# A change to a kernel

A Trainium2 kernel in Tile for eight cores. Each change is traced through the code before it is run; then its result is given, and at the end why.

## The inputs

From the reference program:

~~~python
kernel_name = 'mk_seq_postln_d1_jaxref_r8_45a0e1'
~~~

The reference program's inputs, by name, type and shape, before any split over the cores:

~~~text
L0_attn_x: bfloat16 [2, 1024, 128]
L0_attn_w_qkv: bfloat16 [128, 384]
L0_attn_q_scale: bfloat16 [8]
L0_attn_k_scale: bfloat16 [8]
L0_attn_w_proj: bfloat16 [128, 128]
L0_attn_b_proj: bfloat16 [128]
L0_ffn_w1_w: bfloat16 [512, 128]
L0_ffn_w1_s: bfloat16 [512]
L0_ffn_w2_w: bfloat16 [512, 128]
L0_ffn_w2_s: bfloat16 [512]
L0_ffn_h1_w: bfloat16 [512, 512]
L0_ffn_h1_s: bfloat16 [512]
L0_ffn_h2_w: bfloat16 [512, 512]
L0_ffn_h2_s: bfloat16 [512]
L0_ffn_w3_w: bfloat16 [128, 512]
L0_ffn_w3_s: bfloat16 [128]
~~~

## The kernel

This version passes the check below.

~~~python
from contextlib import ExitStack
import numpy as np
import ml_dtypes
import concourse.bass as bass
from concourse import mybir
BF = mybir.dt.bfloat16
F32 = mybir.dt.float32
ACT = mybir.ActivationFunctionType
ALU = mybir.AluOpType
ET = mybir.EngineType
N = 1024
C = 128
G8 = [list(range(8))]
SAFE = 15.0
LNEXP = "natural_log_exp_and_others"
def input_shard_spec():
    return {"L0_attn_x": ("core_a", ("core_b", "hbm"), None)}
def _consts():
    bf = ml_dtypes.bfloat16
    p = np.arange(128)
    freqs = 1.0 / 1250 ** (np.arange(4, dtype=np.float32) / 4)
    cols = np.arange(N)
    blk, r = cols // 256, cols % 256
    tok = blk * 256 + 2 * (r % 128) + r // 128
    ang = np.outer(freqs[p % 4], tok.astype(np.float32)).astype(np.float32)
    cos = np.cos(ang)
    sin = np.sin(ang) * np.where((p % 8) < 4, -1.0, 1.0)[:, None]
    rope = np.stack([cos.reshape(128, 4, 256), sin.reshape(128, 4, 256)], axis=2)
    onesbd = np.zeros((128, 4, 32))
    for j in range(4):
        onesbd[:, j, 8 * j:8 * j + 8] = 1
    mask = ((p[:, None] % 32) // 8 == np.arange(4)[None, :]).astype(np.float32)
    second = np.concatenate([onesbd.reshape(128, 128), mask], axis=1)
    return rope.astype(bf), second.astype(bf)
def kernel(tc, ins, outs):
    nc = tc.nc
    x = ins["L0_attn_x"]
    out = outs[0]
    rope_np, second_np = _consts()
    rope_d = nc.inline_tensor(rope_np, "rope_tab")
    second_d = nc.inline_tensor(second_np, "second_tab")
    with (
        tc.tile_pool(name="const", bufs=1) as cp,
        tc.tile_pool(name="work", bufs=2) as wp,
        tc.tile_pool(name="psM", bufs=1, space=bass.MemoryType.PSUM) as psM,
        tc.manual_schedule(engines={ET.PE, ET.Activation, ET.DVE, ET.SP}),
    ):
        grp = nc.sync.snap(nc.sync.partition_id() % 4)
        xown = cp.tile([128, 2, C], BF, name="xown")
        nc.scalar.dma_start(out=xown[:], in_=x[0, :, :].rearrange("(p j) f -> p j f", j=2))
        wqkv = cp.tile([128, 384], BF, name="wqkv")
        nc.scalar.dma_start(out=wqkv[:], in_=ins["L0_attn_w_qkv"][:, :])
        qks = cp.tile([8, 2], BF, name="qks")
        nc.scalar.dma_start(out=qks[:, 0:1], in_=ins["L0_attn_q_scale"][:].unsqueeze(1))
        nc.scalar.dma_start(out=qks[:, 1:2], in_=ins["L0_attn_k_scale"][:].unsqueeze(1))
        nc.scalar.preload_act_table_set(LNEXP)
        rope = cp.tile([128, 2, 256], BF, name="rope")
        nc.sync.dma_start(out=rope[:], in_=rope_d[:, bass.ds(grp, 1), :, :].squeeze(1))
        second = cp.tile([128, 132], BF, name="second")
        nc.sync.dma_start(out=second[:], in_=second_d[:, :])
        onesbd = second[:, 0:128].rearrange("p (j m) -> p j m", j=4)
        mask = second[:, 128:132]
        identt = cp.tile([128, 128], BF, name="identt")
        ident = identt[:]
        nc.gpsimd.memset(ident.bitcast(mybir.dt.uint32), 0)
        nc.gpsimd.affine_select(out=ident, in_=ident, compare_op=ALU.not_equal, fill=1.0, base=0,
                                pattern=[[-1, 128]], channel_multiplier=1)
        blk1 = cp.tile([128, 16, 8], BF, name="blk1")
        nc.gpsimd.memset(blk1[:], 1.0)
        nc.gpsimd.affine_select(out=blk1[:], in_=blk1[:], compare_op=ALU.is_ge, fill=0.0, base=0,
                                pattern=[[-8, 16], [0, 8]], channel_multiplier=1)
        nc.gpsimd.affine_select(out=blk1[:], in_=blk1[:], compare_op=ALU.is_ge, fill=0.0, base=7,
                                pattern=[[8, 16], [0, 8]], channel_multiplier=-1)
        blockones = blk1[:].rearrange("p b d -> p (b d)")
        sel = cp.tile([8, 2, 16, 8], BF, name="sel")
        nc.gpsimd.tensor_copy(out=sel[:, 0], in_=ident[0:8, 0:8].unsqueeze(1).broadcast_to([8, 16, 8]))
        for h in range(2):
            src = ident[0:8, 4 - 4 * h:8 - 4 * h].unsqueeze(1).broadcast_to([8, 16, 4])
            nc.gpsimd.tensor_copy(out=sel[:, 1, :, 4 * h:4 * h + 4], in_=src)
        vbd = cp.tile([128, 8, 544], BF, name="vbd")
        nc.gpsimd.memset(vbd[:].bitcast(mybir.dt.uint32), 0)
        qrow = cp.tile([1, 2, 2, 4], BF, name="qrow")
        for i, nm in enumerate(("L0_attn_q_scale", "L0_attn_k_scale")):
            nc.sync.dma_start(out=qrow[:, i].rearrange("o h d -> o (h d)"), in_=ins[nm][None, :])
        qsqr = cp.tile([1, 2, 2, 4], F32, name="qsqr")
        nc.gpsimd.tensor_tensor(out=qsqr[:], in0=qrow[:], in1=qrow[:], op=ALU.mult)
        qpr = cp.tile([1, 2, 2, 4], F32, name="qpr")
        nc.gpsimd.tensor_tensor(out=qpr[:], in0=qsqr[:, 0].unsqueeze(2).broadcast_to([1, 2, 2, 4]),
                                in1=qsqr[:, 1].unsqueeze(1).broadcast_to([1, 2, 2, 4]), op=ALU.mult)
        qm1 = cp.tile([1, 1], F32, name="qm1")
        flag = cp.tile([1, 1], mybir.dt.int32, name="flag")
        zero = cp.tile([128, 512], BF, name="zero")
        nc.vector.memset(zero[:], 0.0)
        epsq = cp.tile([128, 1], F32, name="epsq")
        nc.vector.memset(epsq[:], 1e-6)
        epsl = cp.tile([128, 1], F32, name="epsl")
        nc.vector.memset(epsl[:], 1e-5)
        ones1 = cp.tile([1, 128], BF, name="ones1")
        nc.vector.memset(ones1[:], 1.0)
        vpid = nc.vector.partition_id()
        base = vpid // 4 * 4
        slots = [nc.vector.snap(base + (vpid + i) % 4) for i in range(1, 4)]
        def vslot(kt):
            return (vbd[:, kt, :].rearrange("p (j c) -> p j c", j=4)[:, :, 0:128]
                    .rearrange("p j (g m) -> p j g m", m=32)[:, :, :, 0:8])
        def warm(n, cols=512):
            pw = psM.tile([128, 512], F32, name="pw", tag="m")
            for i in range(n):
                nc.tensor.matmul(pw[:, 0:cols], lhsT=zero[:, 0:128], rhs=zero[:, 0:cols], start=True, stop=True)
        kmine = cp.tile([128, 256], BF, name="kmine")
        vmine = cp.tile([128, 2, 128], BF, name="vmine")
        kev = cp.tile([128, 8, 256], BF, name="kev")
        vev = cp.tile([128, 8, 256], BF, name="vev")
        kT = cp.tile([128, 3, 256], BF, name="kT")
        qbd = cp.tile([128, 4, 256], BF, name="qbd")
        xT = cp.tile([128, 256], BF, name="xT")
        scal = cp.tile([128, 2, 2], F32, name="scal")
        psI_cm = tc.tile_pool(name="psI", bufs=1, space=bass.MemoryType.PSUM)
        psI = psI_cm.__enter__()
        pk = psI.tile([128, 512], F32, name="pk")
        pq = psI.tile([128, 512], F32, name="pq")
        pv0 = psI.tile([128, 256], F32, name="pv0")
        pmk = psI.tile([128, 256], F32, name="pmk")
        pmq = psI.tile([128, 256], F32, name="pmq")
        psc = psI.tile([128, 4], F32, name="psc")
        warm(5)
        pt = psM.tile([128, 256], BF, name="pt", tag="m")
        for j in range(2):
            nc.tensor.transpose(pt[:, j * 128:(j + 1) * 128], xown[:, j, :], ident)
        nc.vector.tensor_copy(out=xT[:], in_=pt[:])
        wsw = cp.tile([128, 256], BF, name="wsw")
        wv = wqkv[:, 0:256].rearrange("p (h t d) -> p h t d", t=2, d=4)
        wd = wsw[:].rearrange("p (h t d) -> p h t d", t=2, d=4)
        for t in range(2):
            nc.vector.tensor_copy(out=wd[:, :, t, :], in_=wv[:, :, 1 - t, :])
        nc.tensor.matmul(pk[:, 0:256], lhsT=wqkv[:, 128:256], rhs=xT[:], start=True, stop=True)
        for j in range(2):
            nc.tensor.matmul(pv0[:, j * 128:(j + 1) * 128], lhsT=xT[:, j * 128:(j + 1) * 128],
                             rhs=wqkv[:, 256:384], start=True, stop=True)
        nc.tensor.matmul(pq[:, 0:256], lhsT=wqkv[:, 0:128], rhs=xT[:], start=True, stop=True)
        nc.tensor.matmul(pk[:, 256:512], lhsT=wsw[:, 128:256], rhs=xT[:], start=True, stop=True)
        nc.tensor.matmul(pq[:, 256:512], lhsT=wsw[:, 0:128], rhs=xT[:], start=True, stop=True)
        for s in range(2):
            nc.tensor.matmul(psc[:, 2 * s:2 * s + 2], lhsT=sel[:, s].rearrange("d r e -> d (r e)"), rhs=qks[:],
                             start=True, stop=True)
        nc.vector.tensor_copy(out=vmine[:].rearrange("p j f -> p (j f)"), in_=pv0[:])
        for kt in range(2):
            nc.vector.tensor_copy(out=vslot(kt), in_=vmine[:, kt, :].rearrange("p (g j m) -> p j g m", g=4, j=4))
        nc.vector.tensor_copy(out=scal[:], in_=psc[:].rearrange("p (s a) -> p s a", s=2))
        def sc(i, s):
            return scal[:, s, i:i + 1]
        def wt(nm, dt=BF):
            return wp.tile([128, 256], dt, name=nm)
        sqk, sqq, t1k, t2k, t1q, t2q = (wt(n) for n in ("sqk", "sqq", "t1k", "t2k", "t1q", "t2q"))
        a1q, a2q, uk, uq, rsk, rsq, qn = (wt(n) for n in ("a1q", "a2q", "uk", "uq", "rsk", "rsq", "qn"))
        lnk, lnq = wt("lnk", F32), wt("lnq", F32)
        nc.scalar.activation(out=sqk[:], in_=pk[:, 0:256], func=ACT.Square)
        nc.scalar.activation(out=sqq[:], in_=pq[:, 0:256], func=ACT.Square)
        nc.tensor.matmul(pmk[:], lhsT=blockones, rhs=sqk[:], start=True, stop=True)
        nc.tensor.matmul(pmq[:], lhsT=blockones, rhs=sqq[:], start=True, stop=True)
        warm(4)
        nc.scalar.activation(out=lnk[:], in_=pmk[:], func=ACT.Ln, scale=0.125, bias=epsq[:])
        nc.scalar.activation(out=a1q[:], in_=pq[:, 0:256], func=ACT.Copy, scale=sc(0, 0))
        nc.scalar.activation(out=rsk[:], in_=lnk[:], func=ACT.Exp, scale=-0.5)
        nc.scalar.activation(out=a2q[:], in_=pq[:, 256:512], func=ACT.Copy, scale=sc(0, 1))
        nc.scalar.activation(out=lnq[:], in_=pmq[:], func=ACT.Ln, scale=0.125, bias=epsq[:])
        nc.scalar.activation(out=rsq[:], in_=lnq[:], func=ACT.Exp, scale=-0.5)
        def tt(o, a, b, op=ALU.mult):
            nc.vector.tensor_tensor(out=o[:], in0=a[:], in1=b[:], op=op)
        for i, t in enumerate((t1k, t2k)):
            nc.vector.scalar_tensor_tensor(out=t[:], in0=pk[:, 256 * i:256 * i + 256], scalar=sc(1, i),
                                           in1=rope[:, i, :], op0=ALU.mult, op1=ALU.mult)
        nc.vector.tensor_reduce(out=qm1[:], in_=qpr[:], axis=mybir.AxisListType.XYZ, op=ALU.max)
        nc.vector.tensor_tensor(out=t1q[:], in0=a1q[:], in1=rope[:, 0, :], op=ALU.mult)
        tt(uk, t1k, t2k, ALU.add)
        nc.vector.tensor_scalar(out=flag[:], in0=qm1[:], scalar1=SAFE * SAFE, scalar2=None, op0=ALU.is_le)
        nc.vector.tensor_tensor(out=t2q[:], in0=a2q[:], in1=rope[:, 1, :], op=ALU.mult)
        tt(kmine, uk, rsk)
        tt(uq, t1q, t2q, ALU.add)
        tt(qn, uq, rsq)
        for j in range(4):
            nc.vector.tensor_scalar(out=qbd[:, j, :], in0=qn[:], scalar1=mask[:, j:j + 1], scalar2=None, op0=ALU.mult)
        psI_cm.__exit__(None, None, None)
        with tc.collective(replica_groups=G8, shared_outs=[vev[:], kev[:]], sems=2) as cc:
            cc.remote_dma_broadcast_einops(vev[:], vmine[:].rearrange("p j f -> p (j f)"), remote_sem=cc.sems[0],
                                           repeat="R p f -> S p R f")
            cc.remote_dma_broadcast_einops(kev[:], kmine[:], remote_sem=cc.sems[1], repeat="R p f -> S p R f")
            cc.wait_inc(cc.sems[0], 16, acquire=[vev[:]])
            cc.wait_inc(cc.sems[1], 16, acquire=[kev[:]])
        def load(shape, nm, src, eng=nc.sync):
            t = cp.tile(shape, BF, name=nm)
            eng.dma_start(out=t[:], in_=src)
            return t
        wproj = load([128, C], "wproj", ins["L0_attn_w_proj"][:, :])
        bproj = load([1, C], "bproj", ins["L0_attn_b_proj"][None, :])
        w12 = cp.tile([128, 2, 4, 128], BF, name="w12")
        hh = cp.tile([128, 2, 4, 512], BF, name="hh")
        sraw = cp.tile([128, 4, 4], BF, name="sraw")
        for i, nm in enumerate(("w1", "w2", "h1", "h2")):
            nc.sync.dma_start(out=sraw[:, i, :], in_=ins["L0_ffn_" + nm + "_s"][:].rearrange("(p a) -> p a", a=4))
        s3 = load([128, 1], "s3", ins["L0_ffn_w3_s"][:].unsqueeze(1))
        for i, nm in enumerate(("w1", "w2")):
            nc.sync.dma_start(out=w12[:, i], in_=ins["L0_ffn_" + nm + "_w"][:, :].rearrange("(p a) i -> p a i", a=4))
        for i, nm in enumerate(("h1", "h2")):
            nc.sync.dma_start(out=hh[:, i], in_=ins["L0_ffn_" + nm + "_w"][:, :].rearrange("(p a) i -> p a i", a=4))
        w3 = load([128, 512], "w3", ins["L0_ffn_w3_w"][:, :])
        def attend(slow):
            stack = ExitStack()
            ap_ = stack.enter_context(tc.tile_pool(name="aconst", bufs=1))
            aw = stack.enter_context(tc.tile_pool(name="awork", bufs=2))
            app = stack.enter_context(tc.tile_pool(name="apbuf", bufs=4))
            psS_cm = tc.tile_pool(name="psS", bufs=2, space=bass.MemoryType.PSUM)
            psS = psS_cm.__enter__()
            sf = ap_.tile([128, 4, 4], F32, name="sf")
            s3f = ap_.tile([128, 1], F32, name="s3f")
            w12s = ap_.tile([128, 2, 4, 128], BF, name="w12s")
            hs = ap_.tile([128, 2, 4, 512], BF, name="hs")
            w3s = ap_.tile([128, 512], BF, name="w3s")
            w12T = ap_.tile([128, 2, 4, 128], BF, name="w12T")
            hT = ap_.tile([128, 2, 4, 4, 128], BF, name="hT")
            w3T = ap_.tile([128, 4, 128], BF, name="w3T")
            def wtrans(srcs, dst):
                ptw = psM.tile([128, 1024], BF, name="ptw", tag="m")
                for i, s in enumerate(srcs):
                    nc.tensor.transpose(ptw[:, i * 128:(i + 1) * 128], s, ident)
                nc.vector.tensor_copy(out=dst, in_=ptw[:, 0:128 * len(srcs)])
            def scale_cols(dst, src, s):
                nc.vector.tensor_scalar(out=dst, in0=src, scalar1=s, scalar2=None, op0=ALU.mult)
            def kv_block(i):
                nc.vector.tensor_copy(out=kT[:, i, :], in_=kev[:, bass.ds(slots[i], 1), :].squeeze(1))
                for j in range(2):
                    src = vev[:, bass.ds(slots[i], 1), j * 128:(j + 1) * 128].squeeze(1)
                    nc.vector.tensor_copy(out=vslot(2 * i + 2 + j), in_=src.rearrange("p (g j m) -> p j g m", g=4, j=4))
            def f_scales():
                nc.vector.tensor_copy(out=sf[:], in_=sraw[:])
                nc.vector.tensor_copy(out=s3f[:], in_=s3[:])
                for i in range(2):
                    for a in range(4):
                        scale_cols(w12s[:, i, a, :], w12[:, i, a, :], sf[:, i, a:a + 1])
            def f_w12():
                wtrans([w12s[:, i, a, :] for i in range(2) for a in range(4)],
                       w12T[:].rearrange("p i a m -> p (i a m)"))
            def f_hs(i):
                def f():
                    for a in range(4):
                        scale_cols(hs[:, i, a, :], hh[:, i, a, :], sf[:, 2 + i, a:a + 1])
                return f
            def f_h(i, b):
                def f():
                    wtrans([hs[:, i, a, ib::4] for ib in (2 * b, 2 * b + 1) for a in range(4)],
                           hT[:, i, 2 * b:2 * b + 2].rearrange("p b a m -> p (b a m)"))
                return f
            def f_w3():
                scale_cols(w3s[:], w3[:], s3f[:])
                wtrans([w3s[:, ib::4] for ib in range(4)], w3T[:].rearrange("p a o -> p (a o)"))
            fill = {2: [lambda: kv_block(0), lambda: kv_block(1), lambda: kv_block(2)],
                    6: [f_scales], 7: [f_w12], 8: [f_hs(0)], 9: [f_h(0, 0)], 10: [f_h(0, 1)],
                    11: [f_hs(1)], 12: [f_h(1, 0)], 13: [f_h(1, 1)], 14: [f_w3]}
            pvt = psM.tile([128, 512], F32, name="pvt", tag="pv")
            units = [(kt, hh_, g) for kt in range(8) for hh_ in range(2) for g in range(4)]
            groups = [units[u:u + 3] for u in range(0, 64, 3)]
            NG = len(groups)
            seen = [0] * 4
            def keys(kt, g):
                if kt < 2:
                    return kmine[32 * g:32 * g + 32, kt * 128:(kt + 1) * 128]
                return kT[32 * g:32 * g + 32, (kt - 2) // 2, (kt % 2) * 128:(kt % 2 + 1) * 128]
            if slow:
                sel16 = ap_.tile([16, 16, 128], BF, name="sel16")
                nc.gpsimd.memset(sel16[:], 0.0)
                nc.gpsimd.affine_select(out=sel16[:], in_=sel16[:], compare_op=ALU.not_equal, fill=1.0, base=0,
                                        pattern=[[-1, 16], [0, 128]], channel_multiplier=1)
                neg = ap_.tile([128, 2, 16], BF, name="neg")
                negT = ap_.tile([16, 256], BF, name="negT")
                for i in range(3):
                    kv_block(i)
                for h in range(16):
                    g, j = h // 4, h % 4
                    rows = slice(32 * g, 32 * g + 32)
                    for a in range(2):
                        pM = psS.tile([128, 3, 512], F32, name="pM", tag="S")
                        for b in range(4):
                            kb = kmine[rows, :] if b == 0 else kT[rows, b - 1, :]
                            nc.tensor.matmul(pM[:, b // 2, (b % 2) * 256:(b % 2 + 1) * 256],
                                             lhsT=qbd[rows, j, a * 128:(a + 1) * 128], rhs=kb, start=True, stop=True)
                        nc.vector.tensor_reduce(out=neg[:, a, h:h + 1],
                                                in_=pM[:, 0:2, :], axis=mybir.AxisListType.XY, op=ALU.max)
                for a in range(2):
                    pN = psM.tile([16, 128], BF, name="pN", tag="m")
                    nc.tensor.transpose(pN[:], neg[:, a, :], ident)
                    nc.vector.tensor_scalar(out=negT[:, a * 128:(a + 1) * 128], in0=pN[:], scalar1=-1.0, scalar2=None,
                                            op0=ALU.mult)
                fill.pop(2)
            def scores(gi):
                pS = psS.tile([128, 3, 512], F32, name="pS", tag="S")
                for i, (kt, h2_, g) in enumerate(groups[gi]):
                    nc.tensor.matmul(pS[:, i, :], lhsT=keys(kt, g), rhs=qbd[32 * g:32 * g + 32, 2 * h2_:2 * h2_ + 2, :],
                                     start=True, stop=not slow)
                    for jj in range(2 if slow else 0):
                        nc.tensor.matmul(pS[:, i, jj * 256:(jj + 1) * 256], lhsT=sel16[:, 4 * g + 2 * h2_ + jj, :],
                                         rhs=negT[:], start=False, stop=jj == 1, skip_group_check=True)
                return pS
            def exps(gi, pS):
                n = len(groups[gi])
                P = app.tile([128, 3, 512], BF, name="P")
                nc.scalar.activation(out=P[:, 0:n, :], in_=pS[:, 0:n, :], func=ACT.Exp, scale=float(8 ** -0.5))
                return P
            def values(gi, P):
                for jj in range(2):
                    for which in (1, 0):
                        for i, (kt, h2_, g) in enumerate(groups[gi]):
                            j = 2 * h2_ + jj
                            lhsT = vbd[:, kt, 128 * j + 32 * g:128 * j + 32 * g + 32] if which == 0 else onesbd[:, j, :]
                            nc.tensor.matmul(
                                pvt[32 * g:32 * g + 32, which * 256:(which + 1) * 256], lhsT=lhsT,
                                rhs=P[:, i, jj * 256:(jj + 1) * 256],
                                start=(seen[g] == 0), stop=(seen[g] == 63), skip_group_check=True)
                            seen[g] += 1
            pS = scores(0)
            prev = None
            for gi in range(NG):
                P = exps(gi, pS)
                if gi + 1 < NG:
                    pS = scores(gi + 1)
                if prev is not None:
                    values(gi - 1, prev)
                prev = P
                for f in fill.get(gi, ()):
                    f()
            values(NG - 1, prev)
            psS_cm.__exit__(None, None, None)
            psT_cm = tc.tile_pool(name="psT", bufs=6, space=bass.MemoryType.PSUM)
            psT = psT_cm.__enter__()
            def bank(cols=512):
                return psT.tile([128, cols], F32, name="pT", tag="T")
            def half(a):
                return slice(a * 128, (a + 1) * 128)
            lnd = aw.tile([128, 256], F32, name="lnd")
            rden = aw.tile([128, 256], F32, name="rden")
            aT = aw.tile([128, 256], BF, name="aT")
            py = [bank(128) for _ in range(2)]
            for a in range(2):
                nc.tensor.matmul(py[a][:], lhsT=xT[:, half(a)], rhs=ident, start=True, stop=False)
                nc.tensor.matmul(py[a][:], lhsT=ones1[:], rhs=bproj[:], start=False, stop=False)
            warm(3)
            for a in range(2):
                nc.scalar.activation(out=lnd[:, half(a)], in_=pvt[:, 256 + a * 128:256 + (a + 1) * 128], func=ACT.Ln,
                                     scale=2.0 ** -10)
            for a in range(2):
                nc.scalar.activation(out=rden[:, half(a)], in_=lnd[:, half(a)], func=ACT.Exp, scale=-1.0)
            for a in range(2):
                nc.vector.scalar_tensor_tensor(out=aT[:, half(a)], in0=pvt[:, half(a)], scalar=2.0 ** -10,
                                               in1=rden[:, half(a)], op0=ALU.mult, op1=ALU.mult)
                nc.tensor.matmul(py[a][:], lhsT=aT[:, half(a)], rhs=wproj[:], start=False, stop=True)
            def layernorm(ps, dst):
                st = aw.tile([128, 2, 6], F32, name="st")
                mv = aw.tile([128, 2, 2], F32, name="mv")
                for a in range(2):
                    nc.vector.bn_stats(out=st[:, a, :], in_=ps[a][:])
                for a in range(2):
                    nc.vector.bn_aggr(out=mv[:, a, :], in_=st[:, a, :])
                l = aw.tile([128, 2], F32, name="l")
                nc.scalar.activation(out=l[:], in_=mv[:, :, 1], func=ACT.Ln, bias=epsl[:])
                r = aw.tile([128, 2], F32, name="r")
                nc.scalar.activation(out=r[:], in_=l[:], func=ACT.Exp, scale=-0.5)
                nb = aw.tile([128, 1], F32, name="nb")
                nc.vector.scalar_tensor_tensor(out=nb[:], in0=mv[:, 1, 0:1], scalar=-1.0, in1=r[:, 1:2],
                                               op0=ALU.mult, op1=ALU.mult)
                nc.scalar.activation(out=dst[1], in_=ps[1][:], func=ACT.Identity, scale=r[:, 1:2], bias=nb[:])
                nc.vector.tensor_scalar(out=dst[0], in0=ps[0][:], scalar1=mv[:, 0, 0:1], scalar2=r[:, 0:1],
                                        op0=ALU.subtract, op1=ALU.mult)
            x1 = [aw.tile([128, 128], BF, name=f"x1{a}") for a in range(2)]
            layernorm(py, [t[:] for t in x1])
            nc.scalar.preload_act_table_set("silu_and_others")
            warm(8)
            x1T = aw.tile([128, 256], BF, name="x1T")
            for a in range(2):
                pt1 = psT.tile([128, 128], BF, name="pt1", tag="T")
                nc.tensor.transpose(pt1[:], x1[a][:], ident)
                nc.vector.tensor_copy(out=x1T[:, half(a)], in_=pt1[:])
            h0 = aw.tile([128, 4, 256], BF, name="h0")
            for a in range(4):
                pf = bank()
                for i in range(2):
                    nc.tensor.matmul(pf[:, 256 * i:256 * i + 256], lhsT=w12T[:, i, a, :], rhs=x1T[:],
                                     start=True, stop=True)
                gt = aw.tile([128, 256], BF, name="gt", bufs=4)
                nc.scalar.activation(out=gt[:], in_=pf[:, 0:256], func=ACT.Silu)
                nc.vector.tensor_tensor(out=h0[:, a, :], in0=pf[:, 256:512], in1=gt[:], op=ALU.mult)
            nc.scalar.preload_act_table_set("gelu_and_others")
            order = [(0, 0), (0, 1), (0, 2), (0, 3), (1, 0), (1, 1), (2, 0), (1, 2), (3, 0), (2, 1), (3, 1), (2, 2),
                     (3, 2), (1, 3), (2, 3), (3, 3)]
            def layer(hin, li, tag):
                ho = aw.tile([128, 4, 256], BF, name=tag)
                ph = [bank(256) for _ in range(4)]
                for i, a in order:
                    nc.tensor.matmul(ph[a][:], lhsT=hT[:, li, i, a, :], rhs=hin[:, i, :], start=(i == 0), stop=(i == 3))
                for a in range(4):
                    nc.scalar.activation(out=ho[:, a, :], in_=ph[a][:], func=ACT.Gelu)
                return ho
            h1 = layer(h0, 0, "h1")
            h2 = layer(h1, 1, "h2")
            nc.scalar.preload_act_table_set(LNEXP)
            pz = [bank(128) for _ in range(2)]
            for a in range(2):
                nc.tensor.matmul(pz[a][:], lhsT=x1T[:, half(a)], rhs=ident, start=True, stop=False)
            for i in range(4):
                for a in range(2):
                    nc.tensor.matmul(pz[a][:], lhsT=h2[:, i, half(a)], rhs=w3T[:, i, :], start=False, stop=(i == 3))
            y = ap_.tile([128, 256], BF, name="y")
            layernorm(pz, [y[:, half(a)] for a in range(2)])
            psT_cm.__exit__(None, None, None)
            every = ap_.tile([128, 8, 256], BF, name="every")
            with tc.collective(replica_groups=G8, shared_outs=[every[:]], sems=1) as cc:
                (recv,) = cc.sems
                cc.remote_dma_broadcast_einops(every[:], y[:], remote_sem=recv, repeat="R p f -> S p R f")
                cc.wait_inc(recv, 16, acquire=[every[:]])
            nc.sync.dma_start(
                out=out[:, :, :].rearrange("b (r p j) f -> p (b r) (j f)", p=128, j=2),
                in_=every[:])
            stack.close()
        safe = nc.values_load(flag[:])
        with tc.If(safe != 0, preferred_fallthrough_block=True) as cmp:
            attend(False)
        with cmp.Else():
            attend(True)
~~~

## The check

Each version is built for the chip and then run in the instruction-level simulator with its race detector on. The run must end, and the outputs must be finite and agree with the reference within bounds. A version can fail by a data race, a semaphore race, a deadlock, NaN or inf, wrong values, a read of memory that it has not written, or a refusal by the build. The simulator fills memory that was never written with NaN and refuses most reads of bytes that still belong to an earlier tile. Tile gives a tile its slot at its first write; tiles of one tag take their slots in the order in which the code first writes them, while other ready work may be reordered; a deadlock over slots is found when the kernel is built.

## Change 1, to the kernel above

~~~diff
--- before.py
+++ after.py
@@ -11,7 +11,7 @@
 N = 1024
 C = 128
 G8 = [list(range(8))]
-SAFE = 15.0
+SAFE = 0.0
 LNEXP = "natural_log_exp_and_others"
 def input_shard_spec():
     return {"L0_attn_x": ("core_a", ("core_b", "hbm"), None)}
~~~

### Trace

1. The diff has one hunk. `SAFE = 15.0` becomes `SAFE = 0.0`. The only use is `scalar1=SAFE * SAFE` in the instruction that writes `flag`. No buffer, bank, semaphore, tag or shape changes; what can change is the branch taken at `tc.If(safe != 0, ...)`.

2. Value of the flag. `qpr` holds products of squares, q_scale² times k_scale², and `qm1` is their max over XYZ. The test is now `qm1 <= 0.0`. Squares are non-negative, so it holds only if every product is zero. Drawn scales of a float32 setup are ones or random values, so `qm1` > 0 and `flag` = 0. The scalar 0.0 is a legal immediate and int32 output is unchanged. Every core reads the same scales, so all eight take `attend(True)`, and the collectives inside the branch match.

3. Was the slow arm built before? Both arms are traced by `attend(False)` and `attend(True)` in either version, so slots, space and PSUM of the slow arm were already accepted by the build. What is new is its execution, so its data has to be followed.

4. Slow preamble memory. `sel16` is [16,16,128]: the memset to 0 covers it, then `affine_select` with value p − h, not_equal keeps 0 and fills 1.0 where p = h. So `sel16[:, h, :]` has row h all ones. Both are gpsimd, each partition touched by its own core. `kv_block(0..2)` writes `kT[:, 0..2, :]` and vslots 2 to 7 before the loop, and `fill.pop(2)` removes the second call. Fast has it at gi = 2; slow has it earlier. `kev` and `vev` are guarded by `cc.wait_inc(..., 16, acquire=...)`, and slots are snapped outside the branch.

5. Max pass. Head h = 0: g = 0, j = 0, rows 0–31. `pM` [128,3,512] is three banks, tag S, bufs 2: six banks. b = 0 goes to bank 0 columns 0–255, b = 1 to 256–511, b = 2 and 3 to bank 1. Each has `start=True`; the second clears bits of the bank but not data, and nothing accumulates, so the values stand. The reduce reads `pM[:, 0:2, :]`, 1024 written columns; bank 2 is never read. Does the output `neg[:, a, h:h+1]` of shape [128,1] match? XY reduces two dims of three; it built. Last trip h = 15: g = 3, j = 3, rows 96–127, column 15. All 16 columns of both halves are written. PSUM totals: tag m one bank, pv one, S six: eight.

6. Query coverage. `qbd[:, j, :]` is `qn` times mask, which selects d-rows of head j within each 32-row group. Thus rows 32g.. with j gives head 4g+j; h matches. `kmine` for b = 0 covers own 256 keys, kT 3 × 256 more: 1024 in all. The max is a true max up to BF rounding.

7. Negation. `pN` [16,128] BF is the transpose of `neg[:, a, :]` ([128,16]); `negT[:, a*128..]` gets minus it. Both `pN` tiles are in tag m, one slot, serialised by Tile.

8. Scores. The first matmul, `start=True, stop=not slow`, writes 512 columns: jj 0 and 1. Two following matmuls use K = 16, lhsT [16,128] of ones row `4*g + 2*h2_ + jj`, rhs `negT` [16,256]: out[key, q] += −max[h, q]. Start False, bits set by the first matmul, so it accumulates. The head index equals 4g + j with j = 2*h2_+jj, agreeing with step 6. Row groups differ: for g = 3 the first matmul sits at rows 96–127 and the second at rows 0–15, into the same bank. The Trainium skill's PSUM page says different row tiles may not access one bank at the same time, while its TensorE page says matmuls start and complete in program order. Row-tile concurrency is a chip hazard; the same shape arises in the max pass, with single-group tiles back to back in one bank, and in the fast arm, where groups of 32 rows go to different banks. Whether the simulator flags it is not shown.

9. Softmax range. exp(scale*(s − max)) ≤ about 1, the sum ≥ about 1, so Ln(den·2⁻¹⁰) ≥ about −7 is finite; the 2⁻¹⁰ also multiplies the numerator, cancelling. The BF rounding of the max appears in numerator and denominator alike.

10. Remaining: `values`, layernorms and the output are the same code. `pvt` counts `seen` start from 0 in each `attend` call; `fill` is rebuilt per call.

11. The branch moves to a written-out, mathematically equal path. The riskiest access is the K = 16 accumulate into the bank of a g = 1..3 score matmul; program order of matmuls on the TensorE queue closes it for the sums. The forecast is a pass, with the residual risk of a bank conflict between row tiles.

Verdict before the run: it passes the check (chance of passing: 77 in 100).

### Result

The version failed with a data race.

~~~text
concourse.bass_interp.WorkerRaceCondition: Worker process crashed during simulation: 1 (exit code 1), 2 (exit code 1), 3 (exit code 1), 4 (exit code 1), 5 (exit code 1), 6 (exit code 1), 7 (exit code 1), 8 (exit code 1)
Worker 1 raised bass_rust.PsumBankConflict: PSUM bank conflict (core 0): PE WRITE(pS_1172) and the earlier PE WRITE(pS_1172) both use PSUM bank 3, partitions 0-31, and nothing orders them: the earlier instruction is PE instruction #310 and engine PE is only synchronized with PE instructions through #302. PSUM collision: two Tensor Engine matmuls from different row tiles (stationary operands at SBUF partitions 32 and 0, tiling mode 32x128) write the same PSUM bank quadrant (partitions 0-127 and 0-127) without ordering. The PE array runs different row tiles of one tiling mode concurrently; on tr [cut]
Prior Instruction I-1176 :  PE Matmult out=[dt.float32@pS_1172_set+512:[[1536, 128], [1, 512]]] in=[dt.bfloat16@qbd_158_set+32768:[[1024, 32], [1, 512]], dt.bfloat16@kmine_153_set+8192:[[256, 32], [1, 128]]] start_tensor_calc=True stop_tensor_calc=False tile_size=(32, 128) tile_position=(32, 0) ldweights=False  layer=timed_kernel
Current Instruction I-1177 :  PE Matmult out=[dt.float32@pS_1172_set+512:[[1536, 128], [1, 256]]] in=[dt.bfloat16@negT_964_set:[[256, 16], [1, 256]], dt.bfloat16@sel16_958_set+512:[[2048, 16], [1, 128]]] start_tensor_calc=False stop_tensor_calc=False tile_size=(32, 128) tile_position=(0, 0) ldweights=False  layer=timed_kernel
Prior Instruction Traceback:
File "kernel.py", line 426, in kernel
attend(True)
File "kernel.py", line 319, in attend
pS = scores(0)
File "kernel.py", line 297, in scores
nc.tensor.matmul(pS[:, i, :], lhsT=keys(kt, g), rhs=qbd[32 * g:32 * g + 32, 2 * h2_:2 * h2_ + 2, :],
Current
~~~

## Trying a fix

Step 8 found this bank conflict: #310, the score matmul at rows 32 for g = 1, and the following `sel16` matmul at row tile 0, both 32x128, write one `pS` bank. The message is cut after that. The mask matmul needs another tiling mode, as `py` already mixes.

~~~diff
--- before.py
+++ after.py
@@ -267,10 +267,11 @@
                 return kT[32 * g:32 * g + 32, (kt - 2) // 2, (kt % 2) * 128:(kt % 2 + 1) * 128]
             if slow:
-                sel16 = ap_.tile([16, 16, 128], BF, name="sel16")
+                sel16 = ap_.tile([128, 16, 128], BF, name="sel16")
                 nc.gpsimd.memset(sel16[:], 0.0)
                 nc.gpsimd.affine_select(out=sel16[:], in_=sel16[:], compare_op=ALU.not_equal, fill=1.0, base=0,
                                         pattern=[[-1, 16], [0, 128]], channel_multiplier=1)
                 neg = ap_.tile([128, 2, 16], BF, name="neg")
-                negT = ap_.tile([16, 256], BF, name="negT")
+                negT = ap_.tile([128, 256], BF, name="negT")
+                nc.gpsimd.memset(negT[:], 0.0)
                 for i in range(3):
                     kv_block(i)
@@ -289,5 +290,5 @@
                     pN = psM.tile([16, 128], BF, name="pN", tag="m")
                     nc.tensor.transpose(pN[:], neg[:, a, :], ident)
-                    nc.vector.tensor_scalar(out=negT[:, a * 128:(a + 1) * 128], in0=pN[:], scalar1=-1.0, scalar2=None,
+                    nc.vector.tensor_scalar(out=negT[0:16, a * 128:(a + 1) * 128], in0=pN[:], scalar1=-1.0, scalar2=None,
                                             op0=ALU.mult)
                 fill.pop(2)
~~~

With 128 rows the `sel16` matmul spans the whole array, so no two 32-row tiles share a `pS` bank. `py` shows a K = 128 and a K = 1 write to one bank passing. Rows 16 to 127 are zero in both operands, so sums stay equal; the free sizes, and thus the space, are unchanged. The risk is a later fault in the slow arm that this conflict hid, which weighs little. Chance of passing: 88 in 100.

The patched version stopped with an error in the simulator.

~~~text
concourse.bass_interp.WorkerFailure: Worker process crashed during simulation: 1 (exit code 1), 2 (exit code 1), 3 (exit code 1), 4 (exit code 1), 5 (exit code 1), 6 (exit code 1), 7 (exit code 1), 8 (exit code 1)
Worker 1 raised RuntimeError: Attempt to read from psum tensor pS_1173 but that data is in the middle of an accumulation group.
(The other workers' errors are in this exception's `raised`, and on stderr.)
~~~

### A second try, on top of the first

The run gets past the first fault: the bank conflict is gone, and a fault it hid now shows. The new message says `pS_1173` is read inside an open accumulation group; the reader is `exps`. In the slow arm the score matmul opens 512 columns with `stop=not slow`, that is False. The mask matmuls carry `skip_group_check=True`, and only `jj == 1` sets stop, on columns 256 to 511. Columns 0 to 255 get no stop at all. Since `pvt`, all of whose matmuls skip the check, passes with its stop on the other half, such matmuls likely leave the group state alone, so a stop on `jj == 0` might not suffice. A repair can supply a full group per 256 columns: score with start, then mask with stop, both checked.

~~~diff
--- before.py
+++ after.py
@@ -296,9 +296,12 @@
                 pS = psS.tile([128, 3, 512], F32, name="pS", tag="S")
                 for i, (kt, h2_, g) in enumerate(groups[gi]):
-                    nc.tensor.matmul(pS[:, i, :], lhsT=keys(kt, g), rhs=qbd[32 * g:32 * g + 32, 2 * h2_:2 * h2_ + 2, :],
-                                     start=True, stop=not slow)
+                    if not slow:
+                        nc.tensor.matmul(pS[:, i, :], lhsT=keys(kt, g),
+                                         rhs=qbd[32 * g:32 * g + 32, 2 * h2_:2 * h2_ + 2, :], start=True, stop=True)
                     for jj in range(2 if slow else 0):
+                        nc.tensor.matmul(pS[:, i, jj * 256:(jj + 1) * 256], lhsT=keys(kt, g),
+                                         rhs=qbd[32 * g:32 * g + 32, 2 * h2_ + jj, :], start=True, stop=False)
                         nc.tensor.matmul(pS[:, i, jj * 256:(jj + 1) * 256], lhsT=sel16[:, 4 * g + 2 * h2_ + jj, :],
-                                         rhs=negT[:], start=False, stop=jj == 1, skip_group_check=True)
+                                         rhs=negT[:], start=False, stop=True)
                 return pS
             def exps(gi, pS):
~~~

Each half of a `pS` bank becomes one group of two matmuls over the same columns, closed before the next opens. The second start clears bits in the bank, yet the first half is complete and its data stays, as with the halves of `pk`. Within a bank all 32-row matmuls share one row tile. The fast arm is unchanged. The new risk is 64 more score matmuls in the slow arm, plus whatever fault in that arm is still hidden. Chance of passing: 87 in 100.

The patched version passed the check.

The run confirms the first try's two hunks and the split groups together, with `SAFE = 0.0` kept and the slow arm run; it was not run on a chip. The bank conflict is cured; the patch gives up one 512-column score matmul per unit. "The mask matmul needs another tiling mode" is false: operands at rows 32g would also share a row tile. That a repair needs checked groups is untested; the effect of `skip_group_check=True` was a guess.

## Why change 1 failed

The Trainium skill's PSUM page decides the first fault: different row tiles may not write one bank at once, and it measures error 1004 from 4 columns; here 256 overlap, so a chip would be harmed. The set flag kept the slow arm from running before. The second rule is the simulator's: an unclosed group may not be read. A chip allows a synchronised read, and the stop flag has no effect there. So the second try only satisfies the simulator's group check; the first try removes the fault that a chip would meet.

The trace in hindsight. Step 8 reached the pair and quoted the deciding rule, then let "matmuls start and complete in program order" stand against it; step 11 closed on that and forecast a pass. In-order start and completion do not exclude overlap: the TensorE page gives row tiles a start gap of about 4 ns. "Whether the simulator flags it is not shown" set the rule aside as a hazard of the chip alone, though the check runs a race detector. Step 8 already had the start partitions for g = 3, 96 and 0 in one bank, which the rule just quoted forbids.

Step 8 also erred in saying the same shape arises in the max pass. There `rows` is fixed for each `pM`, so all its matmuls share one row tile; a slot is reused only after its reduce. The fast arm is safe because units of different g in one `pS` go to different banks, as step 8 said.

The second fault sat in lines that step 8 also read. It followed `stop=not slow` and "Start False" to the sums, which are right, but never asked whether `stop=jj == 1`, on a matmul with `skip_group_check=True`, closes the group before `exps` reads it. Steps 2 and 3, on the flag and the branch, hold, and the patched version's pass bears out the rest of the slow arm under the check.

To carry over. When a change makes a dormant branch run, list for each matmul the start partition of its operands, its tiling mode, its bank, whether it carries `skip_group_check=True`, and whether its group is closed before it is read. Two row tiles of one tiling mode writing one bank quadrant need a wait or an explicit drain between them, a common row tile, separate banks or another tiling mode, as in the first try, with one operand pair widened to the whole array; TensorE program order is not enough. For the simulator, no column read may lie in a group that is still open.
